# A change to a kernel

A Trainium2 kernel in Tile. Each change is traced through the code before it is run; then its result is given, and at the end why.

## The inputs

From the reference program:

~~~python
kernel_name = 'mk_gps_d4_gnn_r8_0fbc34'
~~~

The reference program's inputs, by name, type and shape:

~~~text
x: float32 [1250, 512]
src: int32 [20000]
dst: int32 [20000]
L0_gnn_W: float32 [512, 512]
L0_gnn_b: float32 [512]
L0_mix_ln1_g: float32 [2, 512]
L0_mix_ln1_b: float32 [2, 512]
L0_mix_ln2_g: float32 [2, 512]
L0_mix_ln2_b: float32 [2, 512]
L0_mix_Wq: float32 [2, 512, 512]
L0_mix_bq: float32 [2, 512]
L0_mix_Wk: float32 [2, 512, 512]
L0_mix_bk: float32 [2, 512]
L0_mix_Wv: float32 [2, 512, 512]
L0_mix_bv: float32 [2, 512]
L0_mix_Wo: float32 [2, 512, 512]
L0_mix_bo: float32 [2, 512]
L0_mix_proj: float32 [2, 256, 64]
L0_mix_W1: float32 [2, 512, 2048]
L0_mix_b1: float32 [2, 2048]
L0_mix_W2: float32 [2, 2048, 512]
L0_mix_b2: float32 [2, 512]
L0_ffn_gate_w: float32 [8, 512]
L0_ffn_w1: float32 [8, 512, 128]
L0_ffn_b1: float32 [8, 128]
L0_ffn_w2: float32 [8, 128, 512]
L0_ffn_b2: float32 [8, 512]
L0_ffn_sw1: float32 [512, 512]
L0_ffn_sb1: float32 [512]
L0_ffn_sw2: float32 [512, 512]
L0_ffn_sb2: float32 [512]
L1_gnn_W_l: float32 [512, 512]
L1_gnn_b_l: float32 [512]
L1_gnn_W_r: float32 [512, 512]
L1_gnn_gamma: float32 [512]
L1_gnn_beta: float32 [512]
L1_mix_norm_w: float32 [1, 1, 512]
L1_mix_w_qkv: float32 [512, 1536]
L1_mix_mem_kv: float32 [2, 8, 64, 8]
L1_mix_w_out: float32 [512, 512]
L1_mix_b_out: float32 [512]
L1_mix_out_norm_w: float32 [1, 1, 512]
L1_ffn_gw1: float32 [512, 256]
L1_ffn_gb1: float32 [256]
L1_ffn_gw2: float32 [256, 8]
L1_ffn_gb2: float32 [8]
L1_ffn_we1: float32 [8, 512, 1024]
L1_ffn_be1: float32 [8, 1024]
L1_ffn_we2: float32 [8, 1024, 512]
L1_ffn_be2: float32 [8, 512]
L2_gnn_W1: float32 [512, 512]
L2_gnn_b1: float32 [512]
L2_gnn_W2: float32 [512, 512]
L2_gnn_b2: float32 [512]
L2_mix_Wqkv: float32 [1536, 512]
L2_mix_Wout: float32 [512, 512]
L2_mix_bout: float32 [512]
L2_ffn_gate_w: float32 [512, 8]
L2_ffn_w1: float32 [8, 512, 256]
L2_ffn_w2: float32 [8, 256, 256]
L2_ffn_w3: float32 [8, 256, 512]
L2_ffn_n1: float32 [8, 256]
L2_ffn_n2: float32 [8, 256]
L3_gnn_W: float32 [512, 512]
L3_gnn_b: float32 [512]
L3_mix_W_v: float32 [512, 512]
L3_mix_W_theta: float32 [512, 512]
L3_ffn_gate_w: float32 [8, 512]
L3_ffn_w1: float32 [8, 512, 256]
L3_ffn_b1: float32 [8, 256]
L3_ffn_w2: float32 [8, 256, 512]
L3_ffn_b2: float32 [8, 512]
~~~

## The kernel

This version passes the check below. Parts that the changes do not touch are left out, as marked.

~~~python
from contextlib import ExitStack
import concourse.bass as bass
import concourse.tile as tile
from concourse import mybir
from concourse._compat import with_exitstack
from concourse.masks import make_identity
F32 = mybir.dt.float32
F16 = mybir.dt.float16
BF16 = mybir.dt.bfloat16
I32 = mybir.dt.int32
AF = mybir.ActivationFunctionType
OP = mybir.AluOpType
AX = mybir.AxisListType
T = 1250
D = 512
P = 128
NT, TP = 10, 125
NC = D // P
CH = [(0, 500), (500, 500), (1000, 250)]
H, C = 8, 64
E = 8
NB = 256
NE = 20000
EC = NE // TP
# ... lines 25 to 44 left out
def gps_d4_kernel(ctx: ExitStack, tc: tile.TileContext, a: dict, out: bass.AP):
# ... lines 46 to 51 left out
    dram = ctx.enter_context(tc.tile_pool(name="dram", bufs=1, space=bass.MemoryType.DRAM))
    psum = ctx.enter_context(tc.tile_pool(name="psum", bufs=8, space=bass.MemoryType.PSUM))
    x = None
    AT = None
# ... lines 56 to 106 left out
    def copy(o, i):
        turn[0] += 1
        if turn[0] % 2:
            nc.vector.tensor_copy(o, i)
        else:
            nc.scalar.copy(o, i)
    def bank():
        return psum.tile([P, 512], F32, tag="ps", name="ps")
    def load_w(src, n=D, engine=None):
        k = src.shape[0] // P
        w = wpool.tile([P, NC, D], F32, tag="w", name="w")
        (engine or nc.sync).dma_start(w[:, :k, :n], src.rearrange("(c p) n -> p c n", p=P))
        return w
    def row_bc(src, n=D):
        r = S.small.tile([P, D], F32, tag="row", name="row")
        nc.sync.dma_start(r[:, :n], bass.AP(tensor=src.tensor, offset=src.offset, ap=[[0, P], [1, n]]))
# ... lines 123 to 127 left out
    def tok(t):
        return slice(t * TP, (t + 1) * TP)
    def fea(c):
        return slice(c * P, (c + 1) * P)
    def mm(o, pairs):
        n = len(pairs)
        for i, (l, r) in enumerate(pairs):
            nc.tensor.matmul(o, l, r, start=(i == 0), stop=(i == n - 1))
    def transposed(src):
        ps = bank()
        for c in range(NC):
            nc.tensor.transpose(ps[:, tok(c)], src[:, fea(c)], ident[:TP, :TP])
        return ps[:, :NC * TP].rearrange("p (c t) -> p c t", t=TP)
    def ln_stats(src):
        st = S.small.tile([TP, NT, 6], F32, tag="st", name="st")
        mv = S.small.tile([TP, NT, 2], F32, tag="mv", name="mv")
        for t in range(NT):
            nc.vector.bn_stats(st[:, t, :], src[:, t, :])
# ... lines 146 to 150 left out
    def ln_tile(o, src, mv, rstd, t):
        nc.vector.tensor_scalar(o, src[:, t, :], mv[:, t, 0:1], rstd[:, t:t + 1],
                                op0=OP.subtract, op1=OP.mult)
    def ln_one(o, src, t, between=lambda: None):
        st = S.small.tile([TP, 6], F32, tag="st1", name="st1", bufs=4)
        nc.vector.bn_stats(st, src[:, t, :])
# ... lines 157 to 161 left out
        nc.vector.tensor_scalar(o, src[:, t, :], mv[:, 0:1], mv[:, 2:3], op0=OP.subtract, op1=OP.mult)
        return mv
    def ln_both(pool):
        xn = nat(pool, "xn")
        xnT = trn(pool, "xnT")
        mv, rstd = ln_stats(x)
        for t in range(NT):
            ln_tile(xn[:, t, :], x, mv, rstd, t)
            copy(xnT[:, :, tok(t)], transposed(xn[:, t, :]))
        return xn, xnT
    def ln_T(pool, src=None, gb=None):
        src = x if src is None else src
        xT = trn(pool, "xnT")
        mv, rstd = ln_stats(src)
        for t in range(NT):
            z = S.small.tile([TP, D], F32, tag="z", name="z")
            ln_tile(z, src, mv, rstd, t)
            ps = transposed(z)
            if gb is None:
                copy(xT[:, :, tok(t)], ps)
# ... lines 182 to 184 left out
    def ln_rows(pool, rows, then):
        xT = trn(pool, "xnT")
        for t in range(NT):
# ... lines 188 to 194 left out
            nc.vector.tensor_scalar(z, x[:, t, :], mv[:, 0:1], mv[:, 2:3], op0=OP.subtract, op1=OP.mult)
            move(nc.sync, rows[tok(t), :], z)
            nc.scalar.copy(xT[:, :, tok(t)], transposed(z))
            then(xT, t)
        return xT
    def add_row(dst, row, engine=None):
        for t in range(NT):
            (engine or nc.gpsimd).tensor_tensor(dst[:, t, :], dst[:, t, :], row[:TP, :], op=OP.add)
    def add_to(dst, ps):
        nc.vector.tensor_tensor(dst, ps, dst, op=OP.add)
# ... lines 205 to 208 left out
    def top2(sc):
        r = []
        for i in range(2):
# ... lines 212 to 216 left out
            first = S.small.tile([TP, NT], F32, tag="first", name="first")
            nc.vector.tensor_reduce(first, eq, AX.X, OP.max)
            oh = S.small.tile([TP, NT, E], F32, tag=f"oh{i}", name=f"oh{i}")
            nc.vector.tensor_tensor(oh, rev, bc(first, E), op=OP.is_equal)
            r += [m, oh]
            if i == 0:
                rest = S.small.tile([TP, NT, E], F32, tag="rest", name="rest")
                nc.vector.scalar_tensor_tensor(rest, oh, -3e38, sc, op0=OP.mult, op1=OP.add)
                sc = rest
        return r
    def softmax8(lg):
# ... lines 228 to 230 left out
        nc.vector.tensor_tensor(s, lg, bc(m, E), op=OP.subtract)
# ... lines 232 to 236 left out
    def choice_weights(m1, m2, soft):
        w1 = S.small.tile([TP, NT], F32, tag="w1", name="w1")
        w2 = S.small.tile([TP, NT], F32, tag="w2", name="w2")
        if soft:
            nc.vector.tensor_tensor(w2, m2, m1, op=OP.subtract)
# ... lines 242 to 253 left out
    def place(tmp, n_, m1, oh1, m2, oh2, soft=True, aside=lambda n: None):
# ... lines 255 to 263 left out
        ps = bank()
# ... lines 265 to 269 left out
        aside(3)
# ... lines 271 to 286 left out
        v.tensor_tensor(q[:, 0, :], end[:, 1, :], n[:, 1, :], op=OP.subtract)
        v.tensor_scalar(q[:, 0, :], q[:, 0, :], 2.0 * SL, None, op0=OP.mult)
        v.tensor_scalar(q[:, 1, :], n[:, 1, :], 2.0 * SL, None, op0=OP.mult)
        v.tensor_tensor(q[:, 2, :], end[:, 0, :], n[:, 0, :], op=OP.subtract)
# ... lines 291 to 320 left out
        ps = bank()
# ... lines 322 to 343 left out
        def weights():
            rest = sm("r_rest", [TP, 2, NT])
            v.tensor_copy(rest[:, 0, :], w1)
            v.tensor_copy(rest[:, 1, :], w2)
            piece = sm("r_piece", [TP, 3, 2, NT], BF16)
            for k in range(3):
                v.tensor_copy(piece[:, k], rest)
                if k < 2:
                    v.tensor_tensor(rest, rest, piece[:, k], op=OP.subtract)
# ... lines 353 to 362 left out
    class Experts:
        def __init__(self, pool, rows, idx, exi, weights, rare, ahead=2, bufs=6):
# ... lines 365 to 385 left out
        def start(self):
            for _ in range(self.ahead):
                self.fetch()
        def each(self, first, last):
            for n in range(first, last):
# ... lines 391 to 400 left out
    def by_feature(pool, xg):
        xgT = pool.tile([P, NC, 2 * SL], F32, tag="xgT", name="xgT", bufs=2)
        for j, g in enumerate(xg):
# ... lines 404 to 408 left out
    def put(pool, ps, i, scale, bias=None):
        y = pool.tile([SL, D], F32, tag="y", name="y", bufs=3)
        if bias is None:
            nc.scalar.mul(y, ps, scale)
        else:
            nc.vector.tensor_tensor(y, ps, bias, op=OP.add)
            nc.scalar.mul(y, y, scale)
# ... lines 416 to 418 left out
    def arrive(pool, n, t, k):
# ... lines 420 to 422 left out
        tc.keep_in_program_order(nc.vector.tensor_tensor(x[:, t, :], x[:, t, :], y, op=OP.add))
    def arrive_normed(n, place, use):
        with tc.tile_pool(name="came", bufs=1) as pool:
# ... lines 426 to 430 left out
    class Gate:
# ... lines 432 to 434 left out
        def tile(self, xT, t):
            at = t % 4
            if at == 0:
                self.ps = bank()
            mm(self.ps[:E, tok(at)], [(self.gw[:, c, :], xT[:, c, tok(t)]) for c in range(self.kc)])
            if at == 3 or t == NT - 1:
                o = (t - at) * TP
                nc.vector.tensor_copy(self.T[:, o:o + (at + 1) * TP], self.ps[:E, :(at + 1) * TP])
        def logits(self):
            ps = bank()
            for t in range(NT):
                nc.tensor.transpose(ps[:TP, t * E:(t + 1) * E], self.T[:, tok(t)], ident[:E, :E])
# ... lines 447 to 449 left out
    def load_gate(src):
        k = src.shape[0] // P
        g = S.small.tile([P, NC, E], F32, tag="gw", name="gw")
        nc.sync.dma_start(g[:, :k, :], src.rearrange("(c p) e -> p c e", p=P))
        return g
    def expert_row(pool, src, e):
        r = pool.tile([P, D], F32, tag="erow", name="erow", bufs=3)
        nc.sync.dma_start(r, src[bass.ds(e, 1), :].to_broadcast([P, D]))
# ... lines 458 to 477 left out
    EG = 10
    NEG = EC // EG
    adj = dram.tile([T * T + P, 1], F32, name="adj")
    class Graph:
        def __init__(self, pool, first, x):
            self.pool = pool
            self.next = 0
            nc.vector.tensor_scalar(first, x[:, 7:, :].rearrange("p t d -> p (t d)")[:, :T], 3e38, 0.0,
                                    op0=OP.is_gt, op1=OP.is_lt)
            for t in range(NT):
                move(nc.gpsimd, adj[t * TP * T:(t + 1) * TP * T, :].rearrange("(p d) o -> p (d o)", d=T), first)
            nc.gpsimd.dma_start(adj[T * T:T * T + TP, :], first[:, 0:1])
            n = RARE * SL // 8
            for k in range(8):
                r = (NTI - RARE) * SL + k * n
                nc.gpsimd.dma_start(yd[r:r + n, :], first[:n, :D])
            self.count = pool.tile([TP, EC], F32, name="count")
            self.cell = pool.tile([TP, EC], I32, name="cell")
        def start(self, z):
            pool = self.pool
            with tc.tile_pool(name="edges", bufs=1) as ep:
                half = EC // 2
                ei = ep.tile([half, 2, 2, TP], I32, name="ei")
                for k, n in enumerate(("src", "dst")):
# ... lines 502 to 505 left out
                self.keys = dram.tile([EC, TP], F32, name="keys")
                nc.sync.dma_start(self.keys.rearrange("(p c) e -> p (c e)", c=2), kf.rearrange("p c e -> p (c e)"))
# ... lines 508 to 517 left out
            nc.vector.tensor_scalar(self.off, self.key, self.waste, None, op0=OP.subtract)
# ... lines 519 to 524 left out
        def add(self):
# ... lines 526 to 530 left out
            row = pool.tile([TP, EG, TP], F32, tag="keyrow", name="keyrow", bufs=2)
            at = slice(g * EG, (g + 1) * EG)
            k = self.keys[at, :]
            row_in = bass.AP(tensor=k.tensor, offset=k.offset, ap=[[0, TP], [1, EG * TP]])
            move(nc.sync, row.rearrange("p j e -> p (j e)"), row_in)
            n = self.count[:, at]
            for j in range(EG):
                same = pool.tile([TP, TP], F32, tag="same", name="same", bufs=2)
                nc.vector.scalar_tensor_tensor(same, row[:, j, :], self.key[:, g * EG + j:g * EG + j + 1], self.mask,
                                               op0=OP.is_equal, op1=OP.mult, accum_out=n[:, j:j + 1])
            m = pool.tile([TP, EG], F32, tag="first", name="first", bufs=2)
            nc.vector.scalar_tensor_tensor(m, n, 128.0, self.off[:, at], op0=OP.is_lt, op1=OP.mult)
            nc.vector.tensor_scalar(self.cell[:, at], m, self.waste, None, op0=OP.add)
            for c in range(g * EG, (g + 1) * EG):
                nc.gpsimd.indirect_dma_start(adj, bass.IndirectOffsetOnAxis(ap=self.cell[:, c:c + 1], axis=0),
                                             self.count[:, c:c + 1], None, compute_op=OP.add)
        def fetch(self, pool):
            nonlocal AT, inv_in
            ap = ctx.enter_context(tc.tile_pool(name="adjacency", bufs=1, side="right"))
            AT = ap.tile([TP, NT, T], BF16, name="AT")
            inv_in = ap.tile([P, T], F32, name="inv_in")
            self.into = pool.tile([TP, T], F32, name="into")
            for t in range(NT):
                at = pool.tile([TP, T], F32, tag="at", name="at", bufs=2)
                move(nc.gpsimd, at, adj[t * TP * T:(t + 1) * TP * T, :].rearrange("(p d) o -> p (d o)", d=T))
                nc.vector.tensor_copy(AT[:, t, :], at)
                nc.vector.tensor_reduce(degO[:, t:t + 1], at, AX.X, OP.add)
                if t == 0:
                    nc.gpsimd.tensor_copy(self.into, at)
                else:
                    nc.gpsimd.tensor_tensor(self.into, self.into, at, op=OP.add)
        def degrees(self):
            most = S.small.tile([TP, 1], F32, tag="most", name="most")
            nc.vector.tensor_reduce(most, degO, AX.X, OP.max)
            ps = bank()
            nc.tensor.transpose(ps[:1, :TP], most, ident[:TP, :TP])
            one = S.small.tile([1, 1], F32, tag="one", name="one")
            nc.vector.tensor_reduce(one, ps[:1, :TP], AX.X, OP.max)
            nc.vector.tensor_scalar(heavy, one, 256.0, None, op0=OP.is_gt)
            ps = bank()
            for d in range(NT):
                mm(ps[:TP, d:d + 1], [(self.into[:, tok(d)], ones[:TP, 0:1])])
            nc.vector.tensor_copy(degI, ps[:TP, :NT])
            for c0, cn in CH:
                ps = bank()
                mm(ps[:, :cn], [(ones[:TP, :], self.into[:, c0:c0 + cn])])
                nc.vector.tensor_scalar(inv_in[:, c0:c0 + cn], ps[:, :cn], 1.0, None, op0=OP.max)
            nc.vector.reciprocal(inv_in, inv_in)
    def inv_sqrt_deg(deg):
        r = S.small.tile([TP, NT], F32, tag="dis", name="dis")
# ... lines 581 to 592 stand in the diff
        return ps[:TP, :]
    def gather_T(f, c0, cn, rows):
        ps = bank()
        mm(ps[:, :cn], [(rows[:, s, k, fea(f)], AT[:, s, c0:c0 + cn]) for s in range(NT) for k in range(3)])
        return ps[:, :cn]
    def over(rows, by_node, use):
# ... lines 599 to 607 stand in the diff
                                          .rearrange("(p d) o -> p (d o)", d=T)[:, c0:c0 + cn])
                        lo = pool.tile([TP, 500], BF16, tag="lo", name="lo", bufs=2)
                        nc.vector.tensor_tensor(lo[:, :cn], at[:, :cn], AT[:, s, c0:c0 + cn], op=OP.subtract)
                        for k in range(3):
                            flags = dict(start=(s == 0 and k == 0), stop=(s == NT - 1 and k == 2))
                            if by_node:
                                for (_, o), b in zip(ds, ps):
                                    nc.tensor.matmul(b[:TP, :], lo[:, o:o + TP], rows[:, s, k, :], **flags)
                            else:
                                for f, b in enumerate(ps):
                                    nc.tensor.matmul(b[:, :cn], rows[:, s, k, fea(f)], lo[:, :cn], **flags)
                    if by_node:
                        for (d, _), b in zip(ds, ps):
                            use(d, b[:TP, :])
                    else:
                        for f, b in enumerate(ps):
                            use(f, c0, cn, b[:, :cn])
    soon = {}
    def gained(xT, t, ps, gb):
        g, b, k = gb
        for c in range(NC):
            if c % 2:
                nc.scalar.activation(xT[:, c, tok(t)], ps[:, c, :], AF.Identity, bias=col(b, k + c), scale=col(g, k + c))
            else:
                nc.vector.tensor_scalar(xT[:, c, tok(t)], ps[:, c, :], col(g, k + c), col(b, k + c),
                                        op0=OP.mult, op1=OP.add)
    def l0_front(pool, x0, xn, hs):
        w = load_w(a["L0_gnn_W"])
        b = row_bc(a["L0_gnn_b"])
        bo = row_bc(a["L0_mix_bo"][0])
        yT = trn(pool, "xnT")
        before = None
        for t in range(NT + 1):
            if t < NT:
                mv = ln_one(xn[:, t, :], x0, t)
                r = S.small.tile([TP, 2], F32, tag="r2", name="r2", bufs=4)
                nc.vector.tensor_tensor(r[:, 0:1], mv[:, 2:3], mv[:, 2:3], op=OP.mult)
                nc.scalar.activation(r[:, 1:2], mv[:, 1:2], AF.Sqrt, bias=eps5[:TP], scale=r[:, 0:1])
                nc.vector.reciprocal(r[:, 1:2], r[:, 1:2])
                z = S.small.tile([TP, D], F32, tag="z", name="z")
                nc.vector.tensor_scalar(z, xn[:, t, :], r[:, 1:2], None, op0=OP.mult)
                xnT = S.small.tile([P, NC, TP], F32, tag="xnTt", name="xnTt")
                nc.scalar.copy(xnT, transposed(xn[:, t, :]))
                gained(yT, t, transposed(z), ("L0_mix_ln1_g", "L0_mix_ln1_b", 0))
                nc.gpsimd.tensor_tensor(xn[:, t, :], xn[:, t, :], bo[:TP, :], op=OP.add)
            if before is not None:
                u, m = before
                ps = bank()
                mm(ps[:TP, :], [(m[:, c, :], w[:, c, :]) for c in range(NC)])
                nc.vector.tensor_tensor(hs[:, u, :], ps[:TP, :], b[:TP, :], op=OP.add)
            before = t, xnT
        return yT, z
# ... lines 660 to 671 stand in the diff
            nc.vector.tensor_tensor(x[:, t, :], x[:, t, :], u, op=OP.add)
            nc.gpsimd.tensor_tensor(x[:, t, :], x[:, t, :], xn[:, t, :], op=OP.add)
    NORM = 64.0 ** -0.25
    RATIO = 256.0 ** -0.5
    def l0_attention(pool, i, xm, yT=None, aside=lambda: None):
        if yT is None:
            yT = ln_T(pool, xm, ("L0_mix_ln1_g", "L0_mix_ln1_b", 4 * i))
            add_row(xm, row_bc(a["L0_mix_bo"][i]), nc.vector)
        pj = S.small.tile([P, NB], F32, tag="pj", name="pj", bufs=1)
        nc.sync.dma_start(pj[0:C, :], a["L0_mix_proj"][i])
        nc.sync.dma_start(pj[C:P, :], a["L0_mix_proj"][i])
        cx = pool.tile([P, H, 2, C + 1], F32, tag="cx", name="cx")
        def proj_T(w, c, c0, cn, o, b):
            ps = bank()
            mm(ps[:, :cn], [(w[:, k, fea(c)], yT[:, k, c0:c0 + cn]) for k in range(NC)])
            nc.vector.tensor_scalar(o, ps[:, :cn], col(b, 4 * i + c), NORM, op0=OP.add, op1=OP.mult)
        with tc.tile_pool(name=f"kv{i}", bufs=1) as kp:
            v = kp.tile([TP, NT, H, C + 1], F32, tag="v", name="v")
            nc.vector.memset(v[:, :, :, C:C + 1], 1.0)
            wv = load_w(a["L0_mix_Wv"][i])
            bv = row_bc(a["L0_mix_bv"][i])
            wk = load_w(a["L0_mix_Wk"][i])
            tiny = S.small.tile([P, P], F32, tag="tiny", name="tiny", bufs=1)
            nc.vector.memset(tiny, 1e-4 * RATIO)
            floor = kp.tile([P, H, C + 1], F32, tag="floor", name="floor")
            def values():
                for t in range(NT):
                    ps = bank()
                    mm(ps[:TP, :], [(yT[:, c, tok(t)], wv[:, c, :]) for c in range(NC)])
                    nc.vector.tensor_tensor(v[:, t, :, 0:C], ps[:TP, :].rearrange("p (h c) -> p h c", c=C),
                                            bv[:TP, :].rearrange("p (h c) -> p h c", c=C), op=OP.add)
                ps = bank()
                mm(ps, [(tiny[:TP, :], v[:, t, :, 0:C]) for t in range(NT)])
                nc.vector.tensor_copy(floor[:, :, 0:C], ps.rearrange("p (h c) -> p h c", c=C))
                nc.vector.memset(floor[:, :, C:C + 1], T * 1e-4 * RATIO)
            def keys(c):
                kT = kp.tile([P, T], F32, tag="kT", name="kT", bufs=2)
                for c0, cn in CH:
                    proj_T(wk, c, c0, cn, kT[:, c0:c0 + cn], "L0_mix_bk")
                half = S.small.tile([TP, NT, 2], F32, tag="half", name="half")
                ps = bank()
                for c0, cn in CH:
                    sq = kp.tile([P, 500], F32, tag="sq", name="sq", bufs=2)
                    nc.scalar.activation(sq[:, :cn], kT[:, c0:c0 + cn], AF.Square)
                    for t, o in tiles_of(c0, cn):
                        mm(ps[:TP, 2 * t:2 * t + 2], [(sq[:, o:o + TP], halves)])
                nc.vector.tensor_copy(half, ps[:TP, :2 * NT].rearrange("p (t h) -> p t h", h=2))
                return kT, half
            def dashes(kT, low, t0):
                ex = kp.tile([TP, 2, 2, NB], F32, tag="ex", name="ex", bufs=7)
                ps = [bank() for _ in range(2)]
                for u in range(2):
                    for j in range(2):
                        hp = slice(j * C, (j + 1) * C)
                        mm(ps[j][:TP, u * NB:(u + 1) * NB], [(kT[hp, tok(t0 + u)], pj[hp, :])])
# ... lines 727 to 733 left out
            def weighted(c, low, half):
# ... lines 735 to 748 left out
                for j in range(2):
                    nc.scalar.activation(f[:, j, :], f[:, j, :], AF.Exp, bias=ng[:, j:j + 1], scale=-1.0)
                    w = kp.tile([TP, NT, C + 1], F32, tag=f"vw{j}", name=f"vw{j}", bufs=2)
# ... lines 752 to 754 left out
            class Context:
                def __init__(self, c, vw, ex):
                    self.c, self.vw, self.ex = c, vw, ex
                    self.ps = [bank() for _ in range(2)]
# ... lines 759 to 764 left out
                def end(self):
                    for j in range(2):
                        ct = kp.tile([C + 1, NB], F32, tag="ct", name="ct", bufs=2)
                        nc.scalar.copy(ct, self.ps[j][:C + 1, :NB])
# ... lines 769 to 777 left out
            aside()
            kT, half = keys(0)
            for c in range(NC):
# ... lines 781 to 788 left out
                aside()
# ... lines 790 to 792 left out
                if c + 1 < NC:
                    kT, half = keys(c + 1)
# ... lines 795 to 798 left out
        with tc.tile_pool(name=f"q{i}", bufs=1) as qp:
            wq = load_w(a["L0_mix_Wq"][i])
            wo = load_w(a["L0_mix_Wo"][i])
# ... lines 802 to 823 left out
            def mixed(t, qf):
                qfT = qp.tile([P, H, 2, TP], F32, tag="qfT", name="qfT", bufs=2)
                for h in range(0, H, 2):
                    ps = bank()
                    for k in range(4):
                        nc.tensor.transpose(ps[:, tok(k)], qf[:, h + k // 2, (k % 2) * P:(k % 2 + 1) * P],
# ... lines 830 to 845 left out
                copy(oT, transposed(ov.rearrange("p h c -> p (h c)")))
                ps = bank()
                mm(ps[:TP, :], [(oT[:, c, :], wo[:, c, :]) for c in range(NC)])
                add_to(xm[:, t, :], ps[:TP, :])
            before = None
            for c0, cn in CH:
# ... lines 852 to 856 left out
                for t, o in tiles_of(c0, cn):
# ... lines 858 to 860 left out
                    aside()
                    before = t, qf
            mixed(*before)
    def l0_mlp(pool, i, xm):
        yT = ln_T(pool, xm, ("L0_mix_ln2_g", "L0_mix_ln2_b", 4 * i))
        add_row(xm, row_bc(a["L0_mix_b2"][i]), nc.vector)
        with tc.tile_pool(name=f"mlp{i}", bufs=1) as mp:
# ... lines 868 to 872 left out
    def layer0_mixers():
# ... lines 874 to 876 left out
        with tc.tile_pool(name="l0a", bufs=1) as pool:
            xn = nat(pool, "xn")
            hs = nat(pool, "hs")
            with tc.tile_pool(name="l0n", bufs=1) as lp:
# ... lines 881 to 884 left out
                yT, z = l0_front(pool, x0, xn, hs)
                graph.start(z)
            for i in range(2):
                if i == 0:
                    l0_attention(pool, i, xn, yT, graph.add)
                else:
                    l0_attention(pool, i, xn)
                if i == 0:
                    while graph.next < NEG:
                        graph.add()
                    l0_mlp(pool, i, xn)
                else:
                    gscope.close()
                    x = ctx.enter_context(tc.tile_pool(name="rows", bufs=1, side="right")).tile([TP, NT, D], F32, name="x")
                    with tc.tile_pool(name="fetch", bufs=1) as fp:
                        graph.fetch(fp)
                        load_x(nc.gpsimd, x)
                        l0_mlp(pool, i, xn)
                        graph.degrees()
            with tc.tile_pool(name="gnn", bufs=1) as gp:
                l0_gnn(gp, hs, xn)
# ... lines 906 to 915 left out
    def layer0_ffn():
        DF = 128
        rows = dram.tile([T, D], F32, name="rows0")
        with tc.tile_pool(name="l0o", bufs=1) as op:
            def weights(e, n):
                w1 = op.tile([P, NC, DF], F32, tag="w1", name="w1", bufs=4)
                nc.sync.dma_start(w1, a["L0_ffn_w1"][bass.ds(e, 1), :, :].rearrange("o (c p) f -> p (o c) f", p=P))
                b1 = op.tile([P, 1], F32, tag="b1", name="b1", bufs=4)
                nc.sync.dma_start(b1, a["cols"][:, bass.ds(e + COL["L0_ffn_b1"], 1)])
                w2 = op.tile([P, D], F32, tag="w2", name="w2", bufs=4)
                nc.sync.dma_start(w2, a["L0_ffn_w2"][bass.ds(e, 1), :, :].rearrange("o f h -> f (o h)"))
# ... lines 927 to 930 left out
            def shared():
                hs = {}
                def hidden(c0, cn):
                    hs[c0] = op.tile([P, NC, 500], F32, tag="shT", name="shT", bufs=2)
                    for f in range(NC):
                        ps = bank()
                        mm(ps[:, :cn], [(sw1[:, c, fea(f)], xT[:, c, c0:c0 + cn]) for c in range(NC)])
                        nc.scalar.activation(hs[c0][:, f, :cn], ps[:, :cn], AF.Relu, bias=col("L0_ffn_sb1", f))
                        yield
                def output(c0, cn):
                    for t, o in tiles_of(c0, cn):
                        ps = bank()
                        mm(ps[:TP, :], [(hs[c0][:, k, o:o + TP], sw2[:, k, :]) for k in range(NC)])
# ... lines 944 to 948 left out
            def pieces(n):
                for _ in range(n):
                    next(shared, None)
            shared = shared()
            with tc.tile_pool(name="l0b", bufs=1) as pool:
                gate = Gate(pool, load_gate(a["L0_ffn_gate_w"]))
                for t in range(NT + 1):
                    if t < NT:
                        z = pool.tile([TP, D], F32, tag="z", name="z", bufs=5)
                        ln_one(z, x, t)
                        move(nc.sync, rows[tok(t), :], z)
                        nc.scalar.copy(xT[:, :, tok(t)], transposed(z))
# ... lines 961 to 964 left out
                idx, exi, slot_weights = place(pool, 3, m1, oh1, m2, oh2, soft=False, aside=pieces)
# ... lines 966 to 970 left out
            with tc.tile_pool(name="l0e", bufs=1) as pool:
                def use(_, loads):
                    for tiles, (w1, b1, w2, b2), xg in loads:
# ... lines 974 to 980 left out
                        for j, t in enumerate(tiles):
# ... lines 982 to 989 left out
    class LinearAttention:
# ... lines 991 to 993 left out
        def q_start(self, pool, t, wq):
            ps = bank()
            mm(ps[:TP, :], [(self.xT[:, c, tok(t)], wq[:, c, :]) for c in range(NC)])
# ... lines 997 to 1000 left out
            nc.vector.tensor_tensor(q, pv, bc(m, C), op=OP.subtract)
# ... lines 1002 to 1009 left out
        def q_end(self, pool, q):
            qT = pool.tile([P, NC, TP], F32, tag="qT", name="qT", bufs=3)
            nc.scalar.copy(qT, transposed(q.rearrange("p h c -> p (h c)")))
# ... lines 1013 to 1022 left out
        def v_tile(self, v, t, wv):
            ps = bank()
            mm(ps[:TP, :], [(self.xT[:, c, tok(t)], wv[:, c, :]) for c in range(NC)])
            if self.rs is None:
                nc.scalar.copy(v[:, t, :], ps[:TP, :])
            else:
                nc.scalar.mul(v[:, t, :], ps[:TP, :], self.rs[:, t:t + 1])
        def v_mem(self):
# ... lines 1031 to 1036 left out
            nc.scalar.copy(self.mv, ps[:NMEM, :])
        def k_start(self, kp, c, wk, row):
            nk = T if self.mem is None else T + NMEM
            kT = kp.tile([P, T + NMEM], F32, tag="kT", name="kT", bufs=2)
            for c0, cn in CH:
                ps = bank()
                mm(ps[:, :cn], [(wk[:, k, fea(c)], self.xT[:, k, c0:c0 + cn]) for k in range(NC)])
                if row is None:
                    nc.scalar.copy(kT[:, c0:c0 + cn], ps[:, :cn])
                else:
                    nc.vector.tensor_tensor(kT[:, c0:c0 + cn], ps[:, :cn], row[:, c0:c0 + cn], op=OP.mult)
            if self.mem is not None:
                nc.sync.dma_start(kT[:, T:nk], self.mem[0][2 * c:2 * c + 2].rearrange("h c n -> (h c) n"))
            m = S.small.tile([P, 2], F32, tag="km", name="km")
            nc.vector.tensor_reduce(m[:, 0:1], kT[:, :nk], AX.X, OP.max, negate=True)
            nc.scalar.activation(kT[:, :nk], kT[:, :nk], AF.Exp, bias=m[:, 0:1], accum_out=m[:, 1:2])
            nc.vector.reciprocal(m[:, 1:2], m[:, 1:2])
            if self.scale != 1.0:
                nc.vector.tensor_scalar(m[:, 1:2], m[:, 1:2], self.scale, None, op0=OP.mult)
            return kT, m
        def k_end(self, kp, c, kT, m, v, wo):
            kn = kp.tile([TP, NT, P], F32, tag="kn", name="kn", bufs=1)
            for t0 in range(0, NT, 4):
                k = min(4, NT - t0)
                ps = bank()
                for j in range(k):
                    nc.tensor.transpose(ps[:TP, fea(j)], kT[:, tok(t0 + j)], ident)
                copy(kn[:, t0:t0 + k, :], ps[:TP, :k * P].rearrange("p (t d) -> p t d", d=P))
            pairs = [(v[:, t, fea(c)], kn[:, t, :]) for t in range(NT)]
            if self.mem is not None:
                ps = bank()
                nc.tensor.transpose(ps[:NMEM, :P], kT[:, T:T + NMEM], ident)
                km = S.small.tile([NMEM, P], F32, tag="kmn", name="kmn")
                copy(km, ps[:NMEM, :P])
                pairs.append((self.mv[:, fea(c)], km))
            ps = bank()
            mm(ps[:, :P], pairs)
            cb = S.small.tile([P, P], F32, tag="cb", name="cb")
            nc.vector.memset(cb, 0.0)
            for j in range(2):
                b = slice(j * C, (j + 1) * C)
                nc.vector.tensor_copy(cb[b, b], ps[b, b])
# ... lines 1079 to 1092 stand in the diff
            xn = nat(pool, "n1")
            xnT = trn(pool, "xnT")
            wv, wk, wo = soon["L1"]
            rs = S.small.tile([TP, NT], F32, tag="rs", name="rs", bufs=1)
            att = LinearAttention(pool, xnT, 64.0 ** -0.5, rs, a["L1_mix_mem_kv"])
            v = nat(pool, "n2")
            def turn(t, _, mv):
                n = S.small.tile([TP, 1], F32, tag="norm", name="norm", bufs=3)
                nc.scalar.activation(n, mv[:, 1:2], AF.Sqrt, scale=float(D))
                nc.vector.tensor_scalar(n, n, mv[:, 2:3], 1e-12, op0=OP.mult, op1=OP.max)
                nc.vector.reciprocal(rs[:, t:t + 1], n)
                nc.scalar.copy(xnT[:, :, tok(t)], transposed(xn[:, t, :]))
                if t:
                    att.v_tile(v, t - 1, wv)
            arrive_normed(3, lambda _, t: xn[:, t, :], turn)
            att.v_tile(v, NT - 1, wv)
            for t in range(NT):
                tc.keep_in_program_order(nc.gpsimd.tensor_tensor(x[:, t, :], x[:, t, :], xn[:, t, :], op=OP.add))
            nc.sync.dma_start(scales.rearrange("(t p) o -> p (t o)", p=TP), rs)
# ... lines 1112 to 1123 stand in the diff
            for f in range(NC):
                for c0, cn in CH:
                    nc.vector.tensor_tensor(mT[:, f, c0:c0 + cn], gather_T(f, c0, cn, rows), inv_in[:, c0:c0 + cn], op=OP.mult)
            def more(f, c0, cn, ps):
                nc.vector.tensor_tensor(ps, ps, inv_in[:, c0:c0 + cn], op=OP.mult)
                add_to(mT[:, f, c0:c0 + cn], ps)
            over(rows, False, more)
            hT = pool.tile([P, NC, T], F32, tag="n1", name="hT")
            for f in range(NC):
                st = S.small.tile([P, 5, 6], F32, tag="bst", name="bst")
                for c0, cn in CH:
                    ps = bank()
                    mm(ps[:, :cn], [(wr[:, c, fea(f)], xnT[:, c, c0:c0 + cn]) for c in range(NC)]
                       + [(wl[:, c, fea(f)], mT[:, c, c0:c0 + cn]) for c in range(NC)])
                    nc.scalar.activation(hT[:, f, c0:c0 + cn], ps[:, :cn], AF.Identity, bias=col("L1_gnn_b_l", f))
                    for k in range(c0 // 250, (c0 + cn) // 250):
                        nc.vector.bn_stats(st[:, k, :], hT[:, f, k * 250:(k + 1) * 250])
                mv = S.small.tile([P, 2], F32, tag="bmv", name="bmv")
                nc.vector.bn_aggr(mv, st.rearrange("p k s -> p (k s)"))
                g = S.small.tile([P, 2], F32, tag="bg", name="bg")
                nc.scalar.activation(g[:, 0:1], mv[:, 1:2], AF.Sqrt, bias=eps5)
                nc.vector.reciprocal(g[:, 0:1], g[:, 0:1])
                nc.vector.tensor_tensor(g[:, 0:1], g[:, 0:1], col("L1_gnn_gamma", f), op=OP.mult)
                nc.vector.tensor_tensor(g[:, 1:2], mv[:, 0:1], g[:, 0:1], op=OP.mult)
                nc.vector.tensor_tensor(g[:, 1:2], col("L1_gnn_beta", f), g[:, 1:2], op=OP.subtract)
                nc.scalar.activation(hT[:, f, :], hT[:, f, :], AF.Relu, bias=g[:, 1:2], scale=g[:, 0:1])
            b = row_bc(a["L1_mix_b_out"])
            ow = row_bc(a["L1_mix_out_norm_w"])
            nc.gpsimd.tensor_scalar(ow, ow, SQD, None, op0=OP.mult)
            def turned_back(t):
                ps = bank()
                for c in range(NC):
                    nc.tensor.transpose(ps[:TP, fea(c)], hT[:, c, tok(t)], ident)
                add_to(x[:, t, :], ps[:TP, :])
            def use(t, rows):
                y = op.tile([TP, D], F32, tag="y", name="y", bufs=3)
                nc.vector.tensor_tensor(y, rows, b[:TP, :], op=OP.add)
                z = op.tile([TP, D], F32, tag="z", name="z")
                n = S.small.tile([TP, 1], F32, tag="norm", name="norm", bufs=3)
# ... lines 1163 to 1169 left out
            with tc.tile_pool(name="l1o", bufs=1) as op:
                att.out(op, wq, use)
    def layer1_ffn():
        KH = 8
        rows = dram.tile([T, D], F32, name="rows1")
        with tc.tile_pool(name="l1o", bufs=1) as op:
            c0 = COL["L1_ffn_be1"]
            late = []
            def weights(e, n):
                pools = [wpool] * 3 + [op] if n % 2 == 0 and n < experts.often else [late[0]] * 4
                w = [p.tile([P, NC, D], F32, tag="w", name="w", bufs={wpool: 3, op: 1}.get(p, 4)) for p in pools]
                for u in range(2):
                    nc.sync.dma_start(w[u], a["L1_ffn_we1"][bass.ds(e, 1), :, u * D:(u + 1) * D]
                                      .rearrange("o (c p) h -> p (o c) h", p=P))
                b1 = op.tile([P, KH], F32, tag="b1", name="b1", bufs=3)
                nc.sync.dma_start(b1, a["cols"][:, bass.ds(e * KH + c0, KH)])
                for u in range(2):
                    nc.sync.dma_start(w[2 + u], a["L1_ffn_we2"][bass.ds(e, 1), u * D:(u + 1) * D, :]
                                      .rearrange("o (k p) d -> p (o k) d", p=P))
                return w[0:2], b1, w[2:4], expert_row(op, a["L1_ffn_be2"], e)
            with tc.tile_pool(name="l1b", bufs=1) as pool:
# ... lines 1191 to 1194 left out
                def then(xT, t):
                    for q0, cn in CH:
# ... lines 1197 to 1202 left out
                        for t, _ in tiles_of(q0, cn):
                            gate.tile(gT, t)
                ln_rows(pool, rows, then)
                lg = gate.logits()
                nc.vector.tensor_tensor(lg, lg, gb[:TP, None, :E].to_broadcast([TP, NT, E]), op=OP.add)
                m1, oh1, m2, oh2 = top2(softmax8(lg))
                idx, exi, slot_weights = place(pool, 0, m1, oh1, m2, oh2)
                experts = Experts(op, rows, idx, exi, weights, 4, ahead=1, bufs=5)
                experts.start()
                wsl = slot_weights()
            with tc.tile_pool(name="l1e", bufs=1) as pool:
                late.append(pool)
                def use(_, loads):
                    for tiles, (w1, b1, w2, b2), xg in loads:
                        xgT = by_feature(pool, xg)
                        ns = len(tiles) * SL
                        hT = [pool.tile([P, NC, 2 * SL], F32, tag=f"hT{u}", name=f"hT{u}", bufs=2) for u in range(2)]
                        for f in range(KH):
                            ps = bank()
                            mm(ps[:, :ns], [(w1[f // NC][:, c, fea(f % NC)], xgT[:, c, :ns]) for c in range(NC)])
                            nc.scalar.activation(hT[f // NC][:, f % NC, :ns], ps[:, :ns], AF.Gelu, bias=b1[:, f:f + 1])
                        for j, t in enumerate(tiles):
                            ps = bank()
                            mm(ps, [(hT[k // NC][:, k % NC, j * SL:(j + 1) * SL], w2[k // NC][:, k % NC, :]) for k in range(KH)])
                            put(pool, ps, t, wsl[:, t:t + 1], b2)
                def last():
                    soon["L2"] = [load_w(a["L2_mix_Wqkv"][:, k * D:(k + 1) * D]) for k in (2, 1)] + [load_w(a["L2_mix_Wout"])]
                experts.run(use, last)
    def layer2_mixers():
        with tc.tile_pool(name="l2x", bufs=1) as pool:
            xn = nat(pool, "n1")
            xnT = trn(pool, "xnT")
            wv, wk, wo = soon["L2"]
            att = LinearAttention(pool, xnT, 1.0)
            v = nat(pool, "n2")
            def turn(t, *_):
                nc.scalar.copy(xnT[:, :, tok(t)], transposed(xn[:, t, :]))
                if t:
                    att.v_tile(v, t - 1, wv)
            arrive_normed(0, lambda _, t: xn[:, t, :], turn)
            att.v_tile(v, NT - 1, wv)
            row = S.small.tile([P, D], F32, tag="bias", name="bias", bufs=1)
# ... lines 1245 to 1256 stand in the diff
                    nc.gpsimd.tensor_tensor(x[:, t, :], x[:, t, :], row[:TP, :], op=OP.add)
                att.out(op, wq, use)
            sT = pool.tile([P, NC, T], F32, tag="n2", name="sT")
            for f in range(NC):
                for c0, cn in CH:
                    nc.vector.tensor_tensor(sT[:, f, c0:c0 + cn], gather_T(f, c0, cn, rows), xnT[:, f, c0:c0 + cn], op=OP.add)
            over(rows, False, lambda f, c0, cn, ps: add_to(sT[:, f, c0:c0 + cn], ps))
            with tc.tile_pool(name="l2g", bufs=1) as gp:
                ffn_unit(gp, sT, w1, w2, AF.Relu, lambda f: col("L2_gnn_b1", f), plain_finish(x))
    def rsqrt(pool, v, tag):
        n = v.shape[-1]
        r = pool.tile([SL, n], F32, tag=tag, name=tag)
        h = pool.tile([SL, n], F32, tag=tag + "h", name=tag + "h")
        nc.vector.tensor_scalar(h.bitcast(I32), v.bitcast(I32), 1, None, op0=OP.logical_shift_right)
        nc.vector.tensor_scalar(r.bitcast(I32), h.bitcast(I32), -1.0, float(0x5f3759df), op0=OP.mult, op1=OP.add)
        for _ in range(3):
            nc.vector.tensor_tensor(h, r, r, op=OP.mult)
            nc.vector.tensor_tensor(h, h, v, op=OP.mult)
            nc.vector.tensor_scalar(h, h, -0.5, 1.5, op0=OP.mult, op1=OP.add)
            nc.vector.tensor_tensor(r, r, h, op=OP.mult)
        return r
    def layer2_ffn():
        DH = 256
        GT = 9
        rows = dram.tile([T, D], F32, name="rows2")
        with tc.tile_pool(name="l2o", bufs=1) as op:
            def cols_of(e, name, tag):
                n = op.tile([P, 2], F32, tag=tag, name=tag, bufs=4)
                nc.sync.dma_start(n, a["cols"][:, bass.ds(e * 2 + COL[name], 2)])
                return n
            class Half:
                def __init__(self):
                    self.n = 0
                def __call__(self):
                    if self.n % 2 == 0:
                        self.w = wpool.tile([P, NC, D], F32, tag="w", name="w").rearrange("p c n -> p (c n)")
                    self.n += 1
                    return self.w[:, (self.n - 1) % 2 * 1024:][:, :1024]
            half1, half3 = Half(), Half()
            def weights1(e, n):
                w1 = half1().rearrange("p (c n) -> p c n", c=NC)
                nc.sync.dma_start(w1, a["L2_ffn_w1"][bass.ds(e, 1), :, :].rearrange("o (c p) h -> p (o c) h", p=P))
                return w1
            with tc.tile_pool(name="l2b", bufs=1) as pool:
# ... lines 1301 to 1307 left out
            with tc.tile_pool(name="l2e", bufs=1) as pool:
# ... lines 1309 to 1320 left out
                class Group:
# ... lines 1322 to 1327 left out
                    def first(self, source):
# ... lines 1329 to 1331 left out
                        for _ in self.loads:
# ... lines 1333 to 1345 left out
                    def second(self):
# ... lines 1347 to 1349 left out
                        for i, (o, tiles) in zip(self.loads, self.at):
# ... lines 1351 to 1353 left out
                            nc.sync.dma_start(w2, a["L2_ffn_w2"][bass.ds(e, 1), :, :].rearrange("o (c p) h -> p (o c) h", p=P))
# ... lines 1355 to 1368 left out
                    def third(self):
                        for i, (o, tiles) in zip(self.loads, self.at):
# ... lines 1371 to 1373 left out
                            nc.sync.dma_start(w3, a["L2_ffn_w3"][bass.ds(e, 1), :, :].rearrange("o (c p) h -> p (o c) h", p=P))
# ... lines 1375 to 1380 left out
                            for j, t in enumerate(tiles):
# ... lines 1382 to 1384 left out
                def use(loads, source):
                    n = -(-len(loads) // 3)
                    g = [Group([experts.loads[k][0] for k in loads[i * n:(i + 1) * n]]) for i in range(3)]
                    g[0].first(source)
                    g[1].first(source)
                    g[0].second()
                    g[2].first(source)
# ... lines 1392 to 1397 left out
    def layer3_mixers():
        with tc.tile_pool(name="l3a", bufs=1) as pool:
            xnT, hs = trn(pool, "xnT"), nat(pool, "hs")
            dis = inv_sqrt_deg(degI)
            rows = pool.tile([TP, NT, 3, D], BF16, name="hs3")
            sums = [bank() for _ in range(NC)]
            w = []
            def product(t):
                ps = bank()
                mm(ps[:TP, :], [(xnT[:, c, tok(t)], w[0][:, c, :]) for c in range(NC)])
                nc.scalar.mul(hs[:, t, :], ps[:TP, :], dis[:, t:t + 1])
                thirds(pool, hs[:, t, :], rows[:, t])
            def turn(t, xn, _):
                if t == 0:
                    w.append(load_w(a["L3_gnn_W"], engine=nc.gpsimd))
                nc.scalar.copy(xnT[:, :, tok(t)], transposed(xn))
                for c in range(NC):
                    nc.tensor.matmul(sums[c][:, c * P:], xn[:, fea(c)], xn[:, c * P:],
# ... lines 1416 to 1418 left out
            arrive_normed(1, lambda pool, _: pool.tile([TP, D], F32, tag="xn", name="xn", bufs=3), turn)
# ... lines 1420 to 1424 left out
            for c in range(NC):
                copy(gram[:, c, c * P:], sums[c][:, c * P:])
            for c in range(1, NC):
# ... lines 1428 to 1430 left out
                copy(gram[:, c, :c * P], ps[:, :c * P])
            over(rows, True, lambda d, ps: add_to(hs[:, d, :], ps))
            def graph(t):
                ps = gather(t, rows)
                u = S.small.tile([TP, D], F32, tag="u", name="u")
                nc.vector.tensor_tensor(u, ps, hs[:, t, :], op=OP.add)
                nc.vector.scalar_tensor_tensor(u, u, dis[:, t:t + 1], b[:TP, :], op0=OP.mult, op1=OP.add)
# ... lines 1438 to 1442 left out
            for c in range(NC):
                ps = bank()
                mm(ps, [(gram[:, k, fea(c)], wv[:, k, :]) for k in range(NC)])
                copy(half[:, c, :], ps)
# ... lines 1447 to 1452 left out
            mean = S.small.tile([P, D], F32, tag="row", name="row")
            nc.scalar.copy(mean[:TP, :], ps[:TP, :])
            add_row(x, mean)
            graph(1)
            for c in range(NC):
                ps = bank()
                mm(ps, [(wt[:, k, fea(c)], half[:, k, :]) for k in range(NC)])
                nc.scalar.mul(kv[:, c, :], ps, 1.0 / (T * D ** 0.5))
            for t in range(NT):
# ... lines 1462 to 1464 left out
                mm(ps[:TP, :], [(xnT[:, c, tok(t)], kv[:, c, :]) for c in range(NC)])
                add_to(x[:, t, :], ps[:TP, :])
    def layer3_ffn():
        DF = 256
        rows = dram.tile([T, D], F32, name="rows3")
        with tc.tile_pool(name="l3o", bufs=1) as op:
            def weights(e, n):
# ... lines 1472 to 1475 left out
                nc.sync.dma_start(w1, a["L3_ffn_w1"][bass.ds(e, 1), :, :].rearrange("o (c p) f -> p (o c) f", p=P))
                nc.sync.dma_start(b1, a["cols"][:, bass.ds(e * 2 + COL["L3_ffn_b1"], 2)])
                nc.sync.dma_start(w2, a["L3_ffn_w2"][bass.ds(e, 1), :, :].rearrange("o (k p) d -> p (o k) d", p=P))
                return w1, b1, w2, expert_row(op, a["L3_ffn_b2"], e)
            with tc.tile_pool(name="l3b", bufs=1) as pool:
# ... lines 1481 to 1487 left out
            with tc.tile_pool(name="l3e", bufs=1) as pool:
                def use(_, loads):
                    for tiles, (w1, b1, w2, b2), xg in loads:
# ... lines 1491 to 1497 left out
                        for j, t in enumerate(tiles):
# ... lines 1499 to 1502 left out
            with tc.tile_pool(name="take", bufs=1) as pool:
                for t in range(NT):
                    for k in range(2):
                        arrive(pool, 2, t, k)
                    move(nc.sync, out[tok(t), :], x[:, t, :])
    for stage in (layer0_mixers, layer0_ffn, layer1_mixers, layer1_ffn,
                  layer2_mixers, layer2_ffn, layer3_mixers, layer3_ffn):
        with tc.tile_pool(name="small", bufs=2) as S.small:
# ... lines 1511 to 1513 left out
def _layout(inputs):
    import numpy as np
    given = {k: np.asarray(v) for k, v in inputs.items()}
    packed = {n for n, _ in COLS}
    arrays = {k: np.ascontiguousarray(v.T if k in _TURNED else v) for k, v in given.items() if k not in packed}
    arrays["L0_mix_proj"] = np.ascontiguousarray(given["L0_mix_proj"].transpose(0, 2, 1))
    arrays["cols"] = np.ascontiguousarray(
        np.concatenate([given[n].reshape(-1, P) for n, _ in COLS], axis=0).T)
# ... lines 1522 to 1538 left out
~~~

## The check

Each version is built for the chip and then run in the instruction-level simulator with its race detector on. The run must end, and the outputs must be finite and agree with the reference within bounds. A version can fail by a data race, a semaphore race, a deadlock, NaN or inf, wrong values, a read of memory that it has not written, or a refusal by the build. The simulator fills memory that was never written with NaN and refuses most reads of bytes that still belong to an earlier tile. Tile gives a tile its slot at its first write; tiles of one tag take their slots in the order in which the code first writes them, while other ready work may be reordered; a deadlock over slots is found when the kernel is built.

## Change 1, to the kernel above

~~~diff
--- before.py
+++ after.py
@@ -581,12 +581,13 @@
         nc.scalar.activation(r, deg, AF.Sqrt, bias=ones[:TP, 0:1])
         nc.vector.reciprocal(r, r)
         return r
-    def thirds(pool, src, o):
-        nc.scalar.copy(o[:, 0, :], src)
-        rest = pool.tile([TP, D], F32, tag="rest3", name="rest3")
-        nc.vector.tensor_tensor(rest, src, o[:, 0, :], op=OP.subtract)
-        nc.scalar.copy(o[:, 1, :], rest)
-        nc.vector.tensor_tensor(o[:, 2, :], rest, o[:, 1, :], op=OP.subtract)
+    def thirds(pool, src, o, bufs=1):
+        order = tc.keep_in_program_order
+        order(nc.scalar.copy(o[:, 0, :], src))
+        rest = pool.tile([TP, D], F32, tag="rest3", name="rest3", bufs=bufs)
+        order(nc.vector.tensor_tensor(rest, src, o[:, 0, :], op=OP.subtract))
+        order(nc.scalar.copy(o[:, 1, :], rest))
+        order(nc.vector.tensor_tensor(o[:, 2, :], rest, o[:, 1, :], op=OP.subtract))
     def gather(d, rows):
         ps = bank()
         mm(ps[:TP, :], [(AT[:, s, tok(d)], rows[:, s, k, :]) for s in range(NT) for k in range(3)])
@@ -599,9 +600,9 @@
         some = nc.values_load(heavy[0:1, 0:1], min_val=0, max_val=1)
         with tc.If(some > 0):
             with tc.tile_pool(name="over", bufs=1) as pool:
+                ps = [bank() for _ in range(4)]
                 for c0, cn in CH:
                     ds = tiles_of(c0, cn)
-                    ps = [bank() for _ in range(len(ds) if by_node else NC)]
                     for s in range(NT):
                         at = pool.tile([TP, 500], F32, tag="at", name="at", bufs=2)
                         nc.sync.dma_start(at[:, :cn], adj[s * TP * T:(s + 1) * TP * T, :]
@@ -660,12 +661,17 @@
     def l0_gnn(pool, hs, xn):
         dis = inv_sqrt_deg(degO)
         rows = pool.tile([TP, NT, 3, D], BF16, name="hs3")
-        for t in range(NT):
-            nc.scalar.mul(hs[:, t, :], hs[:, t, :], dis[:, t:t + 1])
-            thirds(pool, hs[:, t, :], rows[:, t])
+        first = [bank() for _ in range(4)]
+        for s in range(NT):
+            nc.scalar.mul(hs[:, s, :], hs[:, s, :], dis[:, s:s + 1])
+            thirds(pool, hs[:, s, :], rows[:, s], 3)
+            for d, ps in enumerate(first):
+                for k in range(3):
+                    nc.tensor.matmul(ps[:TP, :], AT[:, s, tok(d)], rows[:, s, k, :],
+                                     start=(s == 0 and k == 0), stop=(s == NT - 1 and k == 2))
         over(rows, True, lambda d, ps: add_to(hs[:, d, :], ps))
         for t in range(NT):
-            ps = gather(t, rows)
+            ps = first[t][:TP, :] if t < 4 else gather(t, rows)
             u = S.small.tile([TP, D], F32, tag="u", name="u")
             nc.vector.tensor_tensor(u, ps, hs[:, t, :], op=OP.add)
             nc.scalar.activation(u, u, AF.Relu, scale=dis[:, t:t + 1])
@@ -1079,14 +1085,17 @@
             ps = bank()
             mm(ps, [(cb, wo[:, c, :])])
             nc.scalar.mul(self.mix[:, c, :], ps, m[:, 1:2])
-        def keys(self, kp, wk, row, v, wo):
+        def keys(self, kp, wk, row, v, wo, aside):
             last = None
             for c in range(NC):
                 k = self.k_start(kp, c, wk, row)
+                aside()
                 if c:
                     self.k_end(kp, c - 1, *last, v, wo)
+                    aside()
                 last = k
             self.k_end(kp, NC - 1, *last, v, wo)
+            aside()
     def layer1_mixers():
         scales = dram.tile([T, 1], F32, name="scales")
         with tc.tile_pool(name="l1x", bufs=1) as pool:
@@ -1112,12 +1121,14 @@
             wr = load_w(a["L1_gnn_W_r"])
             att.v_mem()
             rows = pool.tile([TP, NT, 3, D], BF16, name="n3")
-            for t in range(NT):
-                thirds(pool, xn[:, t, :], rows[:, t])
+            left = iter(range(NT))
+            def aside():
+                for t, _ in zip(left, range(2)):
+                    thirds(pool, xn[:, t, :], rows[:, t])
             with tc.tile_pool(name="l1k", bufs=1) as kp:
                 row = kp.tile([P, T], F32, name="row")
                 nc.sync.dma_start(row, bass.AP(tensor=scales.tensor, offset=scales.offset, ap=[[0, P], [1, T]]))
-                att.keys(kp, wk, row, v, wo)
+                att.keys(kp, wk, row, v, wo, aside)
             wl = load_w(a["L1_gnn_W_l"])
             wq = normed_w(0, norm_gain())
             mT = pool.tile([P, NC, T], F32, tag="n2", name="mT")
@@ -1245,12 +1256,14 @@
             r1, r2 = row_bc(a["L2_mix_bout"]), row_bc(a["L2_gnn_b2"])
             nc.gpsimd.tensor_tensor(row, r1, r2, op=OP.add)
             rows = pool.tile([TP, NT, 3, D], BF16, name="n3")
-            for t in range(NT):
-                thirds(pool, xn[:, t, :], rows[:, t])
+            left = iter(range(NT))
+            def aside():
+                for t, _ in zip(left, range(2)):
+                    thirds(pool, xn[:, t, :], rows[:, t])
             wq = load_w(a["L2_mix_Wqkv"][:, :D])
             w1, w2 = load_w(a["L2_gnn_W1"]), load_w(a["L2_gnn_W2"])
             with tc.tile_pool(name="l2k", bufs=1) as kp:
-                att.keys(kp, wk, None, v, wo)
+                att.keys(kp, wk, None, v, wo, aside)
             with tc.tile_pool(name="l2o", bufs=1) as op:
                 def use(t, rows):
                     add_to(x[:, t, :], rows)
~~~

### Trace

1. Hunks in order.
- `thirds` gains `bufs=1`, passes it to tag `rest3`, and wraps its four instructions in `tc.keep_in_program_order`.
- `over` takes its PSUM tiles once, `ps = [bank() for _ in range(4)]`, in place of once per chunk.
- `l0_gnn` opens four banks `first`, issues the gather matmuls of nodes tiles 0 to 3 inside the `thirds` loop with `rest3` at three slots, and later uses `first[t]` for t < 4.
- `keys` gains `aside` and calls it after each `k_start` and each `k_end`.
- `layer1_mixers` replaces the loop over ten `thirds` by an iterator `left` and a function `aside`; `rows` has tag `n3`.
- `layer2_mixers` does the same.

2. `thirds`. Does any operand change? The same four instructions run: a ScalarE copy to bf16, a VectorE subtraction into `rest`, a ScalarE copy, a VectorE subtraction. All operands are in SBUF and there is one writer for each piece. The order wrapper takes the returned instruction, the form already seen in `tc.keep_in_program_order(nc.vector.tensor_tensor(x[:, t, :], ...))`. Dependencies run from earlier to later code, so an order that follows the code closes no cycle with them. `thirds` in layer 3 keeps `bufs=1`, which is the pool's own count.

3. `over`. Chunks are (0,500), (500,500), (1000,250), so `ds` has 4, 4 and 2 tiles. With `by_node`, `zip(ds, ps)` pairs 4, 4 and 2 banks; the last two banks stay idle in the third chunk, neither written nor read. Without `by_node`, `enumerate(ps)` gives f = 0..3, equal to NC = 4. May chunk 1 overwrite a bank that chunk 0 still reads? The `use` of chunk 0 reads `b` before the `start=True` matmul of chunk 1 in the code, and it is now the same tile, so the tracked write-after-read holds it. The first matmul carries `start`, which the Trainium skill's PSUM page says clears the bank's written bits over the quadrants written and overwrites. That is sound.

4. `l0_gnn`, banks. The pool has 8 slots of one tag. `first` takes four at s = 0 and holds them until t = 3 of the last loop. `over` takes four: 4 + 4 = 8. Is a ninth needed while all are held? After the `If`, the four of `over` are released; t = 0..3 read `first`, and `gather(4)` is the next new bank, with four slots free. No `bank()` stands between the first matmul and `over`. Slots close.

5. `l0_gnn`, values. Trip s = 0: `hs[:, 0, :]` is scaled, `rows[:, 0]` written, then for d = 0..3 and k = 0..2 a matmul of `AT[:, 0, tok(d)]`; start only at k = 0. Trip s = 5: three additions per bank. Trip s = 9: stop at k = 2. That is the 30 products that `gather` would give. The four accumulation groups are open together, but each has its own bank, so no `start` clears another's bits. `over` adds to `hs` after all `rows` are formed, and `u` is made from `ps` and `hs` afterwards. The values agree.

6. `rest3` grows by 2 x 2048 = 4096 bytes in pool `gnn`. The total cannot be formed from the printed lines; the visible part (l0a about 65,120, right side about 50,480, gnn 36,864, three `w` slots 24,576) is about 177,000 bytes, with the `small` and constant pools to add against roughly 208 KiB. No shortage shows.

7. `keys`, number of calls. c = 0: `k_start`, `aside` (call 1). c = 1: calls 2 and 3. c = 2: calls 4 and 5. c = 3: calls 6 and 7. After the last `k_end`: call 8. Eight calls at two tiles each would be sixteen, enough for ten.

8. Does each call deliver exactly the next two tiles? The lines are `left = iter(range(NT))` and `for t, _ in zip(left, range(2)):`. `zip` asks its first iterator before its second.
- Call 1: left gives 0, range gives 0, body t = 0; left gives 1, range gives 1, body t = 1; left gives 2, then range is at its end, and zip stops. The 2 has been taken from `left` and is dropped.
- Call 2: 3 and 4 in the body; 5 is taken and dropped.
- Call 3: 6 and 7 in the body; 8 is dropped.
- Call 4: 9 in the body; `left` is at its end.
- Calls 5 to 8: nothing.

So `thirds` runs for t = 0, 1, 3, 4, 6, 7, 9. `rows[:, 2]`, `rows[:, 5]` and `rows[:, 8]` are written by no printed line. The plain loop that wrote all ten was removed.

9. Are these three parts read? In `layer1_mixers`, after `keys`, `gather_T(f, c0, cn, rows)` issues `(rows[:, s, k, fea(f)], AT[:, s, c0:c0 + cn]) for s in range(NT) for k in range(3)`. Its first call is f = 0, chunk (0, 500): s = 0 and s = 1 are written, s = 2, k = 0 reads `rows[:, 2, 0, 0:128]`. This tile is made by `rows = pool.tile([TP, NT, 3, D], BF16, name="n3")` and has no other writer shown. The read is of bytes that the tile never wrote: they are either never-written memory or data left by an earlier tile in that part of SBUF, which layer 0 has used heavily. TensorE is the reader, unconditionally, on every schedule.

10. Layer 2 has the same `aside` with the same `zip`, so the same three indices are lost there and read by its `gather_T`. Its `keys` call passes `aside` in the right place. This comes later than layer 1.

11. Space and order in the layer 1 hunk: the `rest3` tile stays at one slot; the `thirds` between `k_start` and `k_end` read `xn`, which the printed code finishes before. Nothing earlier than step 9 fails.

12. Weighing. Layer 0 holds by steps 3 to 5. The certain fault is the lost index in `zip(left, range(2))`: tiles 2, 5 and 8 of `rows` are read by the matmuls in layer 1 without being written. If the bytes held fresh fill, it would be a read of memory not written; bytes of an earlier tile would be refused at the read. Either way the first event is the read itself. The forecast is a read of memory that was never written or still holds another tile's data.

Verdict before the run: it reads memory that it has not written, or goes out of bounds (chance of passing: 3 in 100).

### Result

The version read memory that it had not written, or went out of bounds.

~~~text
RuntimeError: Attempt to read data for sbuf tensor n3_9445 (id: 1100) accessed memory that's potentially conflicting with
  - xgT_8849 (line 402, id: 1006)
  - xgT_8888 (line 402, id: 1010)
~~~

## Trying a fix

Steps 8 and 9 found this fault: n3_9445 is a `rows` tile of tag `n3`, and some of its unwritten bytes still belong to xgT_8849 and xgT_8888 from line 402. The repair must stop dropping indices; step 10 names the same slip in layer 2.

~~~diff
--- before.py
+++ after.py
@@ -1124,5 +1124,5 @@
             left = iter(range(NT))
             def aside():
-                for t, _ in zip(left, range(2)):
+                for _, t in zip(range(2), left):
                     thirds(pool, xn[:, t, :], rows[:, t])
             with tc.tile_pool(name="l1k", bufs=1) as kp:
@@ -1259,5 +1259,5 @@
             left = iter(range(NT))
             def aside():
-                for t, _ in zip(left, range(2)):
+                for _, t in zip(range(2), left):
                     thirds(pool, xn[:, t, :], rows[:, t])
             wq = load_w(a["L2_mix_Wqkv"][:, :D])
~~~

With `range(2)` asked first, `zip` ends before it takes a third index, so calls 1 to 5 of `aside` give 0 to 9 and calls 6 to 8 give nothing. Every part of `rows` is written before `gather_T` reads it. No slot is added. The remaining risk is a second fault after layer 1 that the stopped run hid, such as one in the order wrapper; it looks small. Chance of passing: 92 in 100.

The patched version passed the check.

The run confirms that the kernel passes with both `zip` lines turned; it was not run on a chip. The patch cures the fault: all ten parts of `rows` are now written. It gives up nothing of the change, and the thirds still run inside `keys`. The run tested both edits together, so neither is proven alone. No other printed line shows the slip.

## Why change 1 failed

The rule is Python's: `zip` consumes from its first iterator before it tests the second, so in a `zip` that bounds it a shared iterator must stand after the range; drawing a counted number of items with `next` would also lose none. Before the change, the plain loop `for t in range(NT)` wrote all ten parts, with no iterator kept between calls. A chip would be harmed: the matmuls would take stale bytes as three of the ten source tiles.

The trace in hindsight. Step 8 decided it, running the order of `zip` by hand; step 9 followed the lost indices to the reader. Recounted, the eight calls, the seven tiles written and the three lost agree with the code.

One sum falls short. Step 6 gives a visible part of "about 177,000 bytes" but omits the pool that `over` opens inside `gnn`: two `at` tiles of 2,000 bytes and two `lo` tiles of 1,000, so 183,040.

Step 9 left open whether the bytes were never written or an earlier tile's; the message settles the latter. Step 10's second fault, in layer 2, is real in the code, but the failing run stopped before it could show. The patched version mends it too, keeps the rest of the change and passed, which settles the space doubt of step 6 for the check.

To carry over. When a loop over all tiles is replaced by a shared iterator drained in pieces, run `zip` by hand for two calls: a shared iterator placed first loses one item each time the bounded range ends. Then compare the indices written with those the reader covers.
